# A change to a kernel

A Trainium2 kernel in Tile. Each change is traced through the code before it is run; then its result is given, and at the end why.

## The reference

~~~python
import numpy as np
import jax
import jax.numpy as jnp
def _softmax(x, axis=-1):
    return jax.nn.softmax(x, axis=axis)
def _gelu(x):
    return jax.nn.gelu(x, approximate=True)
def _silu(x):
    return jax.nn.silu(x)
def _sigmoid(x):
    return jax.nn.sigmoid(x)
def _layernorm(x, axis=-1, eps=1e-05):
    m = jnp.mean(x, axis=axis, keepdims=True)
    v = jnp.var(x, axis=axis, keepdims=True)
    return (x - m) / jnp.sqrt(v + eps)
def _scatter_add(tgt, idx, src, axis=0):
    return tgt.at[idx].add(src)
def _segment_sum(src, seg, n):
    return jax.ops.segment_sum(src, seg, n)
kernel_name = 'mk_gnn_preln_d2_gnn_r8_32da44'
def setup_inputs(seed: int=0):
    np.random.seed(seed)
    _w = jnp.asarray
    def _rec_inputs():
        import jax
        import jax.numpy as jnp
        _gk = jax.random.key(seed)
        x = -0.000202 + 1 * jax.random.normal(jax.random.fold_in(_gk, 1), (6250, 64), jnp.float32)
        src = jax.random.randint(jax.random.fold_in(_gk, 2), (200000,), 0, 6250, jnp.int32)
        dst = jax.random.randint(jax.random.fold_in(_gk, 3), (200000,), 0, 6250, jnp.int32)
        _o = jnp.argsort(dst, stable=True)
        src = src[_o]
        dst = dst[_o]
        edge_attr_64 = -8.16379e-05 + 0.999858 * jax.random.normal(jax.random.fold_in(_gk, 12), (200000, 64), jnp.float32)
        return (x, src, dst, edge_attr_64)
    x, src, dst, edge_attr_64 = _rec_inputs()
    def _L0_gnn_setup():
        import jax, jax.numpy as jnp
        import numpy as np
        N_NODES = 12500
        N_EDGES = 150000
        D = 64
        key = jax.random.key(seed)
        k1, k2, k3 = jax.random.split(key, 3)
        x = jax.random.normal(k1, (N_NODES, D), dtype=jnp.float32)
        edge_index = jax.random.randint(k2, (2, N_EDGES), 0, N_NODES, dtype=jnp.int64)
        W = jax.random.normal(k3, (D, D), dtype=jnp.float32) / np.sqrt(D)
        b = jnp.zeros((D,), dtype=jnp.float32)
        return {'x': x, 'edge_index': edge_index, 'W': W, 'b': b}
    _L0_gnn_all = _L0_gnn_setup()
    _L0_gnn_in = {k: v for k, v in _L0_gnn_all.items() if k in ('W', 'b')}
    del _L0_gnn_all
    def _L1_gnn_setup():
        import jax, jax.numpy as jnp
        import numpy as np
        N_NODES = 12500
        N_EDGES = 200000
        D = 64
        def _mlp(x, W1, b1, W2, b2):
            return jnp.dot(jax.nn.relu(jnp.dot(x, W1) + b1), W2) + b2
        key = jax.random.key(seed)
        ks = jax.random.split(key, 12)
        s = lambda fan_in: 1.0 / np.sqrt(fan_in)
        return {'node_x': jax.random.normal(ks[0], (N_NODES, D), jnp.float32), 'edge_x': jax.random.normal(ks[1], (N_EDGES, D), jnp.float32), 'sources': jax.random.randint(ks[2], (N_EDGES,), 0, N_NODES), 'targets': jax.random.randint(ks[3], (N_EDGES,), 0, N_NODES), 'msg_W1': jax.random.normal(ks[4], (3 * D, D), jnp.float32) * s(3 * D), 'msg_b1': jnp.zeros((D,), jnp.float32), 'msg_W2': jax.random.normal(ks[5], (D, D), jnp.float32) * s(D), 'msg_b2': jnp.zeros((D,), jnp.float32), 'upd_W1': jax.random.normal(ks[6], (2 * D, D), jnp.float32) * s(2 * D), 'upd_b1': jnp.zeros((D,), jnp.float32), 'upd_W2': jax.random.normal(ks[7], (D, D), jnp.float32) * s(D), 'upd_b2': jnp.zeros((D,), jnp.float32)}
    _L1_gnn_all = _L1_gnn_setup()
    _L1_gnn_in = {k: v for k, v in _L1_gnn_all.items() if k in ('msg_W1', 'msg_b1', 'msg_W2', 'msg_b2', 'upd_W1', 'upd_b1', 'upd_W2', 'upd_b2')}
    del _L1_gnn_all
    return {'x': x, 'src': src, 'dst': dst, 'edge_attr_64': edge_attr_64, 'L0_gnn_W': _L0_gnn_in['W'], 'L0_gnn_b': _L0_gnn_in['b'], 'L1_gnn_msg_W1': _L1_gnn_in['msg_W1'], 'L1_gnn_msg_b1': _L1_gnn_in['msg_b1'], 'L1_gnn_msg_W2': _L1_gnn_in['msg_W2'], 'L1_gnn_msg_b2': _L1_gnn_in['msg_b2'], 'L1_gnn_upd_W1': _L1_gnn_in['upd_W1'], 'L1_gnn_upd_b1': _L1_gnn_in['upd_b1'], 'L1_gnn_upd_W2': _L1_gnn_in['upd_W2'], 'L1_gnn_upd_b2': _L1_gnn_in['upd_b2']}
def reference(x, src, dst, edge_attr_64, L0_gnn_W, L0_gnn_b, L1_gnn_msg_W1, L1_gnn_msg_b1, L1_gnn_msg_W2, L1_gnn_msg_b2, L1_gnn_upd_W1, L1_gnn_upd_b1, L1_gnn_upd_W2, L1_gnn_upd_b2):
    import jax
    import jax.numpy as jnp
    def _L0_gnn_ref(x, edge_index, W, b):
        import jax, jax.numpy as jnp
        import numpy as np
        N_NODES = 12500
        N_EDGES = 150000
        D = 64
        n = x.shape[0]
        row, col = (edge_index[0], edge_index[1])
        ones = jnp.ones((edge_index.shape[1],), dtype=x.dtype)
        deg = jax.ops.segment_sum(ones, col, num_segments=n) + 1.0
        dis = jax.lax.rsqrt(deg)
        h = x @ W
        norm = dis[row] * dis[col]
        msg = h[row] * norm[:, None]
        agg = jax.ops.segment_sum(msg, col, num_segments=n)
        agg = agg + h * (dis * dis)[:, None]
        out = agg + b
        return x + jax.nn.gelu(out, approximate=False)
    def _L1_gnn_ref(node_x, edge_x, sources, targets, msg_W1, msg_b1, msg_W2, msg_b2, upd_W1, upd_b1, upd_W2, upd_b2):
        import jax, jax.numpy as jnp
        import numpy as np
        N_NODES = 12500
        N_EDGES = 200000
        D = 64
        def _mlp(x, W1, b1, W2, b2):
            return jnp.dot(jax.nn.relu(jnp.dot(x, W1) + b1), W2) + b2
        num_nodes = node_x.shape[0]
        source_x = jnp.take(node_x, sources, axis=0)
        target_x = jnp.take(node_x, targets, axis=0)
        message_in = jnp.concatenate((source_x, target_x, edge_x), axis=1)
        message_x = _mlp(message_in, msg_W1, msg_b1, msg_W2, msg_b2)
        agg = jax.ops.segment_sum(message_x, targets, num_segments=num_nodes)
        update_in = jnp.concatenate((agg, node_x), axis=1)
        return _mlp(update_in, upd_W1, upd_b1, upd_W2, upd_b2)
    edge_index = jnp.stack([src, dst])
    h = jnp.maximum(_layernorm(x, axis=-1), 0.0)
    x = x + _L0_gnn_ref(h, edge_index, L0_gnn_W, L0_gnn_b)
    h = jnp.maximum(_layernorm(x, axis=-1), 0.0)
    x = x + _L1_gnn_ref(h, edge_attr_64, src, dst, L1_gnn_msg_W1, L1_gnn_msg_b1, L1_gnn_msg_W2, L1_gnn_msg_b2, L1_gnn_upd_W1, L1_gnn_upd_b1, L1_gnn_upd_W2, L1_gnn_upd_b2)
    return x
_drawn_inputs = setup_inputs
def setup_inputs(seed=0):
    import zlib
    import numpy as np
    out = dict(_drawn_inputs(seed))
    spreads = {'L0_gnn_b': (0.0, 0.522),
     'L1_gnn_msg_b1': (0.0, 0.1),
     'L1_gnn_msg_b2': (0.0, 0.1),
     'L1_gnn_upd_b1': (0.0, 0.8),
     'L1_gnn_upd_b2': (0.0, 0.606)}
    factors = {}
    for name, (base, spread) in spreads.items():
        noise = np.random.default_rng([zlib.crc32(name.encode()), seed]).standard_normal(out[name].shape)
        drawn = base * np.exp(spread * noise) if base else spread * noise
        out[name] = jnp.asarray(drawn.astype(out[name].dtype))
    for name, factor in factors.items():
        out[name] = (out[name] * factor).astype(out[name].dtype)
    return out
~~~

## The kernel

This version passes the check below. Parts that the changes do not touch are left out, as marked.

~~~python
from contextlib import ExitStack
import concourse.bass as bass
import concourse.tile as tile
from concourse import bass_isa, mybir
from concourse.bass import ds
from concourse.masks import make_identity
from concourse._compat import with_exitstack
F32 = mybir.dt.float32
# ... lines 9 to 14 stand in the diff
PSUM = bass.MemoryType.PSUM
DRAM = bass.MemoryType.DRAM
DVE = mybir.EngineType.DVE
P = 128
# ... lines 19 to 25 stand in the diff
SJ = 28
SE = P * SJ
CAP = 120
RW_ = 72
@with_exitstack
def kernel_body(
    ctx: ExitStack,
    tc: tile.TileContext,
    x: bass.AP,
    src: bass.AP,
    dst: bass.AP,
    edge_attr: bass.AP,
    w0: bass.AP,
    b0: bass.AP,
    mw1: bass.AP,
    mb1: bass.AP,
    mw2: bass.AP,
    mb2: bass.AP,
    uw1: bass.AP,
    ub1: bass.AP,
    uw2: bass.AP,
    ub2: bass.AP,
    out: bass.AP,
):
    nc = tc.nc
    N, D = x.shape
    (E,) = src.shape
    NQ = N // P
    LAST = N - NQ * P
    Q = NQ + 1
    NP = (Q + 1) * P
    C = -(-E // CE)
    TAIL = E - CE
    DONE = ((C - 1) * CE - TAIL) // J
    assert 0 < LAST < P and E > CE and ((C - 1) * CE - TAIL) % J == 0
    EB = NS * SE
    CD = -(-(E - EB) // CE)
    DDONE = (EB + (CD - 1) * CE - TAIL) // J
    assert EB < TAIL and (EB + (CD - 1) * CE - TAIL) % J == 0
    assert RP * RB * RI == E
    NB = -(-(Q * P // G) // P)
    PW = P // (2 * G)
    KA, KB = Q * G, Q * 2 * G
    EPS = 1e-5
    NG = 7
    STEPS = NG + 2
    groups = [(q, min(4, Q - q)) for q in range(0, Q, 4)]
    def reach(e):
        return e * N // E - 48
    order, least_of = [], {}
    taken = ended = 0
    for i in range(1, CD + 1):
        order.append("chunk")
        while taken * CD < NS * STEPS * i:
            order.append("step")
            taken += 1
        s = taken // STEPS
        while ended < len(groups):
            top = sum(groups[ended]) * P
            if i < CD and reach(min(EB + i * CE, TAIL)) < top or s < NS and reach(s * SE) < top:
                break
            if i < CD:
                least_of[NS + i] = top
            if s < NS:
                least_of[s] = top
            order.append("end")
            ended += 1
    order += ["end"] * (len(groups) - ended)
    const = ctx.enter_context(tc.tile_pool(name="const", bufs=1))
    dram = ctx.enter_context(tc.tile_pool(name="dram", bufs=1, space=DRAM))
    def edges(v, c0, c1, e0=0):
        return v[e0 + c0 * CE : e0 + c1 * CE].rearrange("(c p j) -> p c j", p=P, j=J)
    def tail(v):
# ... lines 99 to 104 stand in the diff
    nc.sync.dma_start(dstr, dst.rearrange("(p b i) -> p b i", b=RB, i=RI))
    xs = const.tile([P, Q, D], F32, name="xs")
    nc.vector.memset(xs[:, NQ:, :], 0.0)
    nc.scalar.dma_start(xs[:, :NQ, :], x[: NQ * P].rearrange("(q p) d -> p q d", p=P))
    nc.scalar.dma_start(xs[:LAST, NQ, :], x[NQ * P :])
    w0_sb = const.tile([D, D], F32, name="w0_sb")
    nc.sync.dma_start(w0_sb, w0)
    b0_sb = const.tile([P, D], F32, name="b0_sb")
    nc.sync.dma_start(b0_sb, b0[None, :].to_broadcast([P, D]))
    w1a = const.tile([D, D], F32, name="w1a")
    nc.sync.dma_start(w1a, mw1[:D])
    srcd = const.tile([P, CD, J], I32, name="srcd")
    nc.scalar.dma_start(srcd[:, : CD - 1, :], edges(src, 0, CD - 1, EB))
    nc.scalar.dma_start(srcd[:, CD - 1, :], tail(src))
    def with_bias(name, w, b):
        t = const.tile([D + 1, D], F32, name=name)
# ... lines 121 to 138 left out
    iota = const.tile([P, P], F32, name="iota")
    nc.gpsimd.iota(iota, pattern=[[1, P]], base=0, channel_multiplier=0,
                   allow_small_or_imprecise_dtypes=True)
    iota_h = const.tile([P, P], BF16, name="iota_h")
    nc.vector.tensor_copy(iota_h, iota)
# ... lines 144 to 146 left out
    nc.gpsimd.iota(iota_k, pattern=[[1, KB]], base=1, channel_multiplier=0,
# ... lines 148 to 150 left out
    ones = const.tile([P, P], F32, name="ones")
    nc.vector.memset(ones, 1.0)
    w2u = const.tile([D + 1, D], F32, name="w2u")
    with tc.tile_pool(name="wu", bufs=1) as pool, tc.tile_pool(name="wu_ps", bufs=1, space=PSUM) as psum:
# ... lines 155 to 161 left out
    def layernorm_relu(pool, v, h, n):
        mean = pool.tile([P, n], F32, name="mean")
        nc.vector.tensor_reduce(mean, v, AX.X, ALU.add)
        nc.vector.tensor_scalar(mean, mean, 1.0 / D, None, op0=ALU.mult)
        xc = pool.tile([P, n, D], F32, name="xc")
        nc.vector.tensor_tensor(xc, v, mean[:, :, None].to_broadcast([P, n, D]), ALU.subtract)
        nc.scalar.activation(h, xc, AF.Square)
        var = pool.tile([P, n], F32, name="var")
        nc.vector.tensor_reduce(var, h, AX.X, ALU.add)
        std = pool.tile([P, n], F32, name="std")
        nc.scalar.activation(std, var, AF.Sqrt, bias=eps_sb, scale=1.0 / D)
        rstd = pool.tile([P, n], F32, name="rstd")
        nc.vector.reciprocal(rstd, std)
        nc.vector.scalar_tensor_tensor(h, xc, 0.0, rstd[:, :, None].to_broadcast([P, n, D]),
                                       op0=ALU.max, op1=ALU.mult)
    def bank(psum, bufs=3):
        return psum.tile([P, 512], F32, name="bank", bufs=bufs)
    def feature_major(psum, h, q0, n, bufs=3):
        for i, (q, k) in enumerate(blocks(4, n)):
# ... lines 181 to 186 left out
    def blocks(step, end=Q):
        return [(q, min(step, end - q)) for q in range(0, end, step)]
    xh = kp.tile([P, Q, D], F32, name="xh")
    dis = const.tile([P, Q], F32, name="dis")
    x1 = xs
    hT = const.tile([D + 1, NP], F32, name="hT")
# ... lines 193 to 197 left out
    zero = kp.tile([P, 7 * RW_], F32, name="zero")
# ... lines 199 to 207 left out
    def set_dis(pool, pdeg):
        deg = pool.tile([P, Q], F32, name="deg1")
        nc.vector.tensor_scalar(deg, pdeg, 1.0, None, op0=ALU.add)
        nc.scalar.activation(deg, deg, AF.Sqrt)
        nc.vector.reciprocal(dis, deg)
    def set_gs(psum, gs):
        for q, n in blocks(8):
# ... lines 215 to 218 left out
            nc.vector.tensor_tensor(gs[:, q : q + n, :], ph[:, :n, :],
                                    dis[:, q : q + n, None].to_broadcast([P, n, D]), ALU.mult)
    def node_steps(pool, psum, t, q0, n):
        s = slice(q0, q0 + n)
        nc.vector.tensor_mul(t, t, dis[:, s, None].to_broadcast([P, n, D]))
        nc.vector.tensor_add(t, t, b0_sb[:, None, :].to_broadcast([P, n, D]))
# ... lines 225 to 231 left out
        nc.vector.tensor_reduce(mean, v, AX.X, ALU.add)
        nc.vector.tensor_scalar(mean, mean, 1.0 / D, None, op0=ALU.mult)
        xc = pool.tile([P, 7, D], F32, name="xc")[:, :n]
        nc.vector.tensor_tensor(xc, v, mean[:, :, None].to_broadcast([P, n, D]), ALU.subtract)
# ... lines 236 to 239 left out
        nc.vector.tensor_reduce(var, h, AX.X, ALU.add)
        yield "act"
        std = pool.tile([P, 7], F32, name="std")[:, :n]
        nc.scalar.activation(std, var, AF.Sqrt, bias=eps_sb, scale=1.0 / D)
# ... lines 244 to 246 left out
        nc.vector.scalar_tensor_tensor(h, xc, 0.0, rstd[:, :, None].to_broadcast([P, n, D]),
                                       op0=ALU.max, op1=ALU.mult)
        for q, k in blocks(4, n):
# ... lines 250 to 252 left out
                nc.tensor.transpose(pt[:, i, :], h[:, q + i, :], ident)
            yield "act"
            nc.scalar.copy(hT[:D, (q0 + q) * P : (q0 + q + k) * P],
                           pt[:, :k, :].rearrange("d q p -> d (q p)"))
        yield "pe"
        pn = bank(psum)[:, : n * D].rearrange("p (q d) -> p q d", d=D)
        for i in range(n):
            nc.tensor.matmul(pn[:, i, :], hT[:D, (q0 + i) * P : (q0 + i + 1) * P], w1a,
                             start=True, stop=True)
        yield "act"
        a = pool.tile([P, 7, D], F32, name="a1")[:, :n]
        nc.scalar.copy(a, pn)
        nc.sync.dma_start(table1[q0 * P : (q0 + n) * P, :].rearrange("(q p) d -> p q d", p=P), a)
    key_a = kp.tile([P, NB * P], F32, name="key_a")
    key_b = kp.tile([P, NB * P // 2], F32, name="key_b")
    KS = 8
# ... lines 269 to 274 stand in the diff
    with tc.tile_pool(name="tb", bufs=1) as tb:
        ti = tb.tile([P, 4], I32, name="ti")
        nc.gpsimd.iota(ti[:, :1], pattern=[[0, 1]], base=0, channel_multiplier=1)
        nc.vector.tensor_scalar(ti[:, 1:2], ti[:, :1], KS - 1, None, op0=ALU.bitwise_and)
        nc.vector.tensor_scalar(ti[:, 2:3], ti[:, :1], 3, None, op0=ALU.arith_shift_right)
        tf = tb.tile([P, 3], F32, name="tf")
        nc.vector.tensor_copy(tf[:, :2], ti[:, 1:3])
        nc.vector.tensor_scalar(tf[:, 2:], tf[:, :1], float(KS - 1), None, op0=ALU.is_equal)
        num = tb.tile([P, P], I32, name="num")
        nc.gpsimd.iota(num, pattern=[[1, P]], base=0, channel_multiplier=0)
        nbit = tb.tile([P, KS, P], I32, name="nbit")
        for k in range(KS - 1):
            nc.vector.tensor_scalar(nbit[:, k, :], num, k, 1, op0=ALU.arith_shift_right,
                                    op1=ALU.bitwise_and)
        nc.vector.tensor_tensor(nbit[:, KS - 1, :], num, ti[:, 1:2].to_broadcast([P, P]),
                                ALU.arith_shift_right)
        nc.vector.tensor_scalar(nbit[:, KS - 1, :], nbit[:, KS - 1, :], 1, None,
                                op0=ALU.bitwise_and)
# ... lines 293 to 422 stand in the diff
            nc.gpsimd.memset(t[:, :, KS - 1, :], 1.0)
# ... lines 424 to 444 stand in the diff
                    for to, c in ((e * P, slice(0, P)), (2 * P + e * (GS - P), slice(P, GS))):
                        nc.sync.dma_start(
                            bits_d[b0_ + j].rearrange("w i k s -> (w i) k s")[:, :, to : to + c.stop - c.start],
                            lo[e::2, j, :, c])
            ka = oh.tile([P, 2, P], F32, name="ka", bufs=2)
            nc.vector.scalar_tensor_tensor(ka[:, :n], hi[:, :n, :P], float(G), d4[:, :n, :P],
                                           op0=ALU.mult, op1=ALU.add)
            kb = oh.tile([P, 2, GS - P], F32, name="kb", bufs=2)
            nc.vector.scalar_tensor_tensor(kb[:, :n], hi[:, :n, P:], float(2 * G), d4[:, :n, P:],
                                           op0=ALU.mult, op1=ALU.add)
            nc.vector.tensor_scalar(kb[:, :n], kb[:, :n], odd, None, op0=ALU.add)
            kt = oh.tile([P, 2, 2, P], F16, name="kt", bufs=2)
            nc.vector.scalar_tensor_tensor(kt[:, 0, :n], ka[:, :n], 1.0, ok[:, :n, :P],
                                           op0=ALU.add, op1=ALU.mult)
            for i in range(2):
                c = slice(i * (GS - P), (i + 1) * (GS - P))
                nc.vector.scalar_tensor_tensor(kt[:, 1, :n, c], kb[:, :n], 1.0, ok[:, :n, P:],
                                               op0=ALU.add, op1=ALU.mult)
            for i, to in enumerate((key_a, key_b)):
                pk = psum.tile([P, 2, P], F16, name="pk")
                for j in range(n):
                    nc.tensor.transpose(pk[:, j, :], kt[:, i, j, :], ident_h)
                if i < 1:
                    nc.vector.tensor_copy(to[:, b0_ * P : (b0_ + n) * P],
                                          pk[:, :n].rearrange("p b g -> p (b g)"))
                else:
                    pkv = pk[:, :n].rearrange("p b (g two) -> p (b g) two", two=2)
                    c = slice(b0_ * P // 2, (b0_ + n) * P // 2)
# ... lines 473 to 485 stand in the diff
    at_i = const.tile([1, NS + CD], I32, name="at_i")
    more_i = const.tile([1, 1], I32, name="more_i")
    nc.vector.memset(more_i, 1)
    flag = kp.tile([P, NS + 1], F32, name="flag")
    bits = kp.tile([P, NS, SJ, 2], I32, name="bits")
    hib = kp.tile([P, NS, SJ], BF16, name="hib")
    with tc.tile_pool(name="win", bufs=1) as win, \
         tc.tile_pool(name="win_ps", bufs=1, space=PSUM) as psum:
        dstd = win.tile([P, CD, J], I32, name="dstd")
        nc.sync.dma_start(dstd[:, : CD - 1, :], edges(dst, 0, CD - 1, EB))
        nc.sync.dma_start(dstd[:, CD - 1, :], tail(dst))
        dstb = win.tile([P, NS, SJ], I32, name="dstb")
        srcb = win.tile([P, NS, SJ], I32, name="srcb")
        nc.sync.dma_start(dstb, dst[:EB].rearrange("(s p j) -> p s j", p=P, j=SJ))
        nc.scalar.dma_start(srcb, src[:EB].rearrange("(s p j) -> p s j", p=P, j=SJ))
# ... lines 501 to 508 left out
        base = win.tile([P, NS + CD], F32, name="base")
        nc.vector.tensor_copy(base, pbase)
        nc.vector.tensor_scalar(at_i, base[:1], float(NP - P), 0.0, op0=ALU.min, op1=ALU.max)
        off = win.tile([P, CD, J], F32, name="off")
        nc.vector.tensor_tensor(off, dstd, base[:, NS:, None].to_broadcast([P, CD, J]), ALU.subtract)
        offb = win.tile([P, NS, SJ], F32, name="offb")
        nc.vector.tensor_tensor(offb, dstb, base[:, :NS, None].to_broadcast([P, NS, SJ]),
                                ALU.subtract)
        first = off[:, :, 0:1].to_broadcast([P, CD, J])
        last = off[:, :, J - 1 : J].to_broadcast([P, CD, J])
        nc.vector.tensor_tensor(sel, off, first, ALU.not_equal)
# ... lines 520 to 525 left out
        for i, top_ in least_of.items():
            nc.gpsimd.memset(want[:, i : i + 1], float(top_))
        nc.vector.tensor_tensor(want, base, want, ALU.is_lt)
        nc.vector.tensor_reduce(more[:, 5:], want, AX.X, ALU.max)
        nc.vector.tensor_reduce(more[:, 4:5], third.rearrange("p c j -> p (c j)"), AX.X, ALU.max)
        for i, v in enumerate((off.rearrange("p c j -> p (c j)"),
                               offb.rearrange("p s j -> p (s j)"))):
            nc.vector.tensor_reduce(more[:, i : i + 1], v, AX.X, ALU.max)
            nc.vector.tensor_reduce(more[:, 2 + i : 3 + i], v, AX.X, ALU.min)
        nc.vector.tensor_scalar(more[:, :2], more[:, :2], float(P), None, op0=ALU.is_ge)
        nc.vector.tensor_scalar(more[:, 2:4], more[:, 2:4], 0.0, None, op0=ALU.is_lt)
        nc.vector.tensor_reduce(flag[:, NS:], more, AX.X, ALU.max)
        nc.vector.tensor_reduce(nsel, sel, AX.X, ALU.add)
# ... lines 539 to 542 left out
        nc.vector.tensor_scalar(bits[:, :, :, 0], srcb, P - 1, None, op0=ALU.bitwise_and)
        nc.vector.tensor_scalar(srcb, srcb, 7, None, op0=ALU.arith_shift_right)
        nc.vector.tensor_copy(hib, srcb)
    class General:
        def __init__(self, pool):
            self.dsti = pool.tile([P, C, J], I32, name="dsti", bufs=1)
            self.srci = pool.tile([P, C, J], I32, name="srci", bufs=1)
            nc.sync.dma_start(self.dsti[:, : C - 1, :], edges(dst, 0, C - 1))
            nc.sync.dma_start(self.dsti[:, C - 1, :], tail(dst))
            nc.scalar.dma_start(self.srci[:, : C - 1, :], edges(src, 0, C - 1))
            nc.scalar.dma_start(self.srci[:, C - 1, :], tail(src))
            self.dstf = pool.tile([P, C, J], F32, name="dstf", bufs=1)
            self.rel = pool.tile([P, C, J], F32, name="rel", bufs=1)
            self.at = pool.tile([P, C], F32, name="at", bufs=1)
            self.at_i = pool.tile([1, C], I32, name="at_ig", bufs=1)
            with tc.tile_pool(name="gw", bufs=1) as win:
# ... lines 559 to 561 left out
                nc.vector.tensor_reduce(least, self.dstf, AX.X, ALU.min, negate=True)
                nc.vector.tensor_reduce(most, self.dstf, AX.X, ALU.max)
# ... lines 564 to 567 left out
                nc.vector.tensor_scalar(self.at, nleast, -1.0, None, op0=ALU.mult)
                span = win.tile([P, C], F32, name="span")
                nc.vector.tensor_add(span, amost, nleast)
                widest = win.tile([1, 1], I32, name="widest")
                nc.vector.tensor_reduce(widest, span[:1], AX.X, ALU.max)
                quot = win.tile([1, 1], I32, name="quot")
                nc.vector.tensor_scalar(quot, widest, 7, None, op0=ALU.arith_shift_right)
                passes_sb = pool.tile([1, 1], I32, name="passes_sb", bufs=1)
                nc.vector.tensor_scalar(passes_sb, quot, 1.0, None, op0=ALU.add)
            nc.vector.memset(self.dsti[:DONE, C - 1, :], -1)
            nc.vector.memset(self.dstf[:DONE, C - 1, :], -1.0)
            self.passes = nc.values_load(
                passes_sb[0:1, 0:1], min_val=1, max_val=NP // P + 1,
                skip_runtime_bounds_check_because="it is a span of node numbers / 128 + 1")
        def windows(self):
            nc.vector.tensor_tensor(self.rel, self.dstf,
                                    self.at[:, :, None].to_broadcast([P, C, J]), ALU.subtract)
            nc.vector.tensor_scalar(self.at_i, self.at[:1], float(NP - P), 0.0, op0=ALU.min,
                                    op1=ALU.max)
        def next_windows(self):
            nc.vector.tensor_scalar(self.at, self.at, float(P), None, op0=ALU.add)
    def window_of(at_i, c):
        return nc.values_load(at_i[0:1, c : c + 1], engines=[DVE], min_val=0, max_val=NP - P,
                              skip_runtime_bounds_check_because="it is clamped to this range")
    def one_hot(pool, c, rel):
        m = pool.tile([P, J, P], F32, name="m", bufs=3)
        for j in range(J):
            nc.vector.tensor_scalar(m[:, j, :], iota, rel[:, c, j : j + 1], None, op0=ALU.is_equal)
        return m
    def gather(pool, c, srci, table, bufs=4):
        g = pool.tile([P, J, D], F32, name="g", bufs=bufs)
        for j in range(J):
            nc.gpsimd.indirect_dma_start(
                out=g[:, j, :], out_offset=None, in_=table[:, :],
                in_offset=bass.IndirectOffsetOnAxis(ap=srci[:, c, j : j + 1], axis=0))
        return g
    def section_events(pool, psum, at, pace, placed):
        qs = pool.tile([P, Q, SJ], BF16, name="qs", bufs=1)
        nc.vector.tensor_copy(qs, iota_h[:, :Q, None].to_broadcast([P, Q, SJ]))
# ... lines 607 to 609 left out
        shift = pool.tile([P, 7], I32, name="shift", bufs=1)
        nc.gpsimd.iota(shift, pattern=[[1, 7]], base=0, channel_multiplier=0)
        spare = pool.tile([P, SJ], F32, name="spare", bufs=1)
        nc.gpsimd.iota(spare, pattern=[[P, SJ]], base=CAP * Q, channel_multiplier=1,
                       allow_small_or_imprecise_dtypes=True)
        class Section:
# ... lines 616 to 619 left out
            def mark(self):
                self.has = pool.tile([P, Q, SJ + 1], BF16, name="has", bufs=1)
                nc.vector.tensor_tensor(self.has[:, :, 1:],
                                        hib[:, self.s, None, :].to_broadcast([P, Q, SJ]), qs,
                                        ALU.is_equal)
# ... lines 625 to 631 left out
            def scan(self):
                self.upto = pool.tile([P, Q, SJ + 1], BF16, name="upto", bufs=1)
                nc.vector.tensor_tensor_scan(self.upto.rearrange("p q j -> p (q j)"),
                                             run.rearrange("p q j -> p (q j)"),
                                             self.has.rearrange("p q j -> p (q j)"), 0.0,
                                             op0=ALU.mult, op1=ALU.add)
            def place(self):
                s, upto = self.s, self.upto
                nc.vector.tensor_mul(upto[:, :, 1:], upto[:, :, 1:], self.has[:, :, 1:])
                place = pool.tile([P, SJ], F32, name="place")
                nc.vector.tensor_reduce(place, upto[:, :, 1:].rearrange("p q j -> p j q"), AX.X,
                                        ALU.add)
                nc.vector.tensor_reduce(flag[:, s : s + 1], place, AX.X, ALU.max)
                nc.vector.scalar_tensor_tensor(place, place, float(Q), hib[:, s], op0=ALU.mult,
                                               op1=ALU.add)
# ... lines 647 to 661 left out
            def load(self, j0, n):
                own = edge_attr[self.s * SE : (self.s + 1) * SE].rearrange("(p j) d -> p j d", j=SJ)
# ... lines 664 to 681 left out
            def put(self, j0, n):
                nc.scalar.copy(self.rows[:, j0 : j0 + n, :D], self.py[:, :n])
                for j in range(j0, j0 + n):
                    put = nc.gpsimd.indirect_dma_start(
                        out=sorted_[self.s][:, :], in_=self.rows[:, j, :], in_offset=None,
                        out_offset=bass.IndirectOffsetOnAxis(ap=self.to[:, j : j + 1], axis=0)).ins
# ... lines 688 to 709 left out
    with tc.If(is_bad < 1) as branch:
        with tc.tile_pool(name="cw", bufs=2) as cw, tc.tile_pool(name="cn", bufs=1) as cn, \
             tc.tile_pool(name="c_ps", bufs=2, space=PSUM) as psum:
# ... lines 713 to 725 left out
            def count(n, i, a, ol):
                w, q = divmod(n, NQD)
                pc = psum.tile([P, 2, 512], F32, name="pc")
                for u in range(2):
                    pr = w * PW + q * QP + i + u
                    for e in range(3):
                        key, col, m, name = ((key_a, 2 * pr + e, KA, "cka") if e < 2 else
                                             (key_b, pr, KB, "ckb"))
                        ok = cw.tile([P, m], BF16, name=name, bufs=12 if e < 2 else 6)
# ... lines 735 to 775 left out
            def at(n, engine, f):
# ... lines 777 to 830 left out
            over = cn.tile([P, NS + 1], F32, name="over")
# ... lines 832 to 837 left out
    with branch.Else():
        with tc.tile_pool(name="gen", bufs=1) as gen:
# ... lines 840 to 843 left out
            with tc.tile_pool(name="gen_oh", bufs=3) as oh, \
                 tc.tile_pool(name="gen_ps", bufs=2, space=PSUM) as psum:
                ti = oh.tile([P, C, J], I32, name="ti", bufs=1)
                hi = oh.tile([P, C, J], F32, name="hi", bufs=1)
# ... lines 848 to 852 left out
                pdeg = psum.tile([P, Q], F32, name="pdeg", bufs=1)
                for c in range(C):
                    ol = oh.tile([P, J, P], BF16, name="ol")
                    oq = oh.tile([P, J, Q], BF16, name="oq")
# ... lines 857 to 871 left out
            with tc.tile_pool(name="e0", bufs=1) as pool, \
                 tc.tile_pool(name="e0_ps", bufs=3, space=PSUM) as psum:
# ... lines 874 to 885 left out
            with tc.tile_pool(name="mid", bufs=2) as mid, \
                 tc.tile_pool(name="mid_ps", bufs=2, space=PSUM) as psum:
# ... lines 888 to 928 left out
    with tc.If(is_more < 1) as rows:
        with tc.tile_pool(name="r1", bufs=2) as pool, \
             tc.tile_pool(name="r1_ps", bufs=1, space=PSUM) as psum:
# ... lines 932 to 1024 left out
            def set_code():
                with tc.tile_pool(name="cd", bufs=1) as cd:
# ... lines 1027 to 1060 left out
            def sections():
# ... lines 1062 to 1064 left out
                for s in range(NS):
# ... lines 1066 to 1089 left out
                    for k in range(NG):
                        if s + 1 < NS:
                            load(s + 1, after, k)
                        oh = pool.tile([P, 2, NG, CAP], BF16, name="oh")
                        for t in range(2):
                            for g, n in ((0, 4), (4, 3)):
# ... lines 1096 to 1100 left out
                                nc.scalar.activation(oh[:, t, g : g + n, :], pl[:, :n], AF.Relu,
                                                     bias=six)
# ... lines 1103 to 1143 left out
    with rows.Else():
# ... lines 1145 to 1147 left out
        with tc.tile_pool(name="e1", bufs=2) as pool, \
             tc.tile_pool(name="e1_ps", bufs=1, space=PSUM) as psum:
# ... lines 1150 to 1210 left out
        with tc.tile_pool(name="end", bufs=2) as pool, \
             tc.tile_pool(name="end_ps", bufs=4, space=PSUM) as psum:
# ... lines 1213 to 1218 left out
def kernel(**inputs):
# ... lines 1220 to 1226 left out
    for name in _INS:
        a = _np.ascontiguousarray(inputs[name])
        arrays[f"in_{name}_dram"] = a
        args.append(nc.dram_tensor(f"in_{name}_dram", a.shape, _mybir.dt.from_np(a.dtype), kind="ExternalInput").ap())
    for i, (shape, dtype) in enumerate(_OUTS):
        dt = _mybir.dt.from_np(_np.dtype(dtype))
        args.append(nc.dram_tensor(f"out_{i}_dram", shape, dt, kind="ExternalOutput").ap())
# ... lines 1234 to 1238 left out
~~~

## The check

Each version is built for the chip and then run in the instruction-level simulator with its race detector on. The run must end, and the outputs must be finite and agree with the reference within bounds. A version can fail by a data race, a semaphore race, a deadlock, NaN or inf, wrong values, a read of memory that it has not written, or a refusal by the build. The simulator fills memory that was never written with NaN and refuses most reads of bytes that still belong to an earlier tile. Tile gives a tile its slot at its first write; tiles of one tag take their slots in the order in which the code first writes them, while other ready work may be reordered; a deadlock over slots is found when the kernel is built.

## Change 1, to the kernel above

~~~diff
--- before.py
+++ after.py
@@ -9,6 +9,7 @@
 BF16 = mybir.dt.bfloat16
 F16 = mybir.dt.float16
 I32 = mybir.dt.int32
+I16 = mybir.dt.int16
 AF = mybir.ActivationFunctionType
 ALU = mybir.AluOpType
 AX = mybir.AxisListType
@@ -19,7 +20,6 @@
 J = 8
 CE = P * J
 RP, RB, RI = 125, 16, 100
-RW = 7
 G = 4
 GS = 192
 NS = 22
@@ -99,6 +99,8 @@
         return v[TAIL:E].rearrange("(p j) -> p j", j=J)
     keep = tc.tile_pool(name="keep", bufs=1)
     kp = keep.__enter__()
+    group_pool = tc.tile_pool(name="groups", bufs=1)
+    gp = group_pool.__enter__()
     count_pool = tc.tile_pool(name="cnt", bufs=1)
     cp = count_pool.__enter__()
     dstr = cp.tile([RP, RB, RI], I32, name="dstr")
@@ -269,6 +271,7 @@
     CS = 2 * GS
     bits_d = [dram.tile([4, PW, KS, CS], BF16, name=f"bits{b}") for b in range(NB)]
     table = kp.tile([P, PW, P], BF16, name="table")
+    quarter = gp.tile([P, 4], F32, name="quarter")
     hs = kp.tile([P, Q, 3, D], BF16, name="hs")
     bad_i = kp.tile([1, 1], I32, name="bad_i")
     upper_b = kp.tile([P, P], BF16, name="upper_b")
@@ -293,130 +296,151 @@
         own = tb.tile([P, 2, P], F32, name="own")
         nc.vector.tensor_reduce(own[:, 0, :], nbit[:, : KS - 1, :].rearrange("p k n -> p n k"),
                                 AX.X, ALU.add)
-        nc.vector.tensor_scalar(own[:, 0, :], own[:, 0, :], -2.0, float(KS + 1), op0=ALU.mult,
+        nc.vector.tensor_scalar(own[:, 0, :], own[:, 0, :], -2.0, KS - 1 + 2.0 / 2 ** (KS - 1), op0=ALU.mult,
                                 op1=ALU.add)
         nc.vector.tensor_scalar(own[:, 0, :], own[:, 0, :], tf[:, 2:], None, op0=ALU.mult)
         nc.vector.tensor_scalar(own[:, 1, :], nbit[:, KS - 1, :], 4.0, -2.0, op0=ALU.mult,
                                 op1=ALU.add)
+        part_of = tb.tile([P, 1], I32, name="part_of")
+        nc.vector.tensor_scalar(part_of, ti[:, 1:2], -1.0, 127.0, op0=ALU.mult, op1=ALU.add)
+        nc.vector.tensor_scalar(part_of, part_of, 23, None, op0=ALU.logical_shift_left)
+        nc.vector.tensor_scalar(own[:, 1, :], own[:, 1, :], part_of.bitcast(F32), None, op0=ALU.mult)
         nc.vector.tensor_add(own[:, 0, :], own[:, 0, :], own[:, 1, :])
         pair = tb.tile([P, PW], F32, name="pair")
         nc.vector.tensor_scalar(pair, iota[:, :PW], tf[:, 1:2], None, op0=ALU.is_equal)
         nc.vector.tensor_tensor(table, own[:, :1, :].to_broadcast([P, PW, P]),
                                 pair[:, :, None].to_broadcast([P, PW, P]), ALU.mult)
-    degs = kp.tile([P, Q], F32, name="degs")
-    miss = kp.tile([P, 2], F32, name="miss")
-    with tc.tile_pool(name="oh", bufs=3) as oh, tc.tile_pool(name="d_ps", bufs=1, space=PSUM) as psum:
-        rel = cp.tile([P, RB, RI], BF16, name="rel")
-        nc.vector.memset(rel, -1.0)
-        basef = cp.tile([P, RB], F32, name="basef")
-        nc.vector.memset(basef, float(NP))
-        nc.vector.tensor_copy(basef[:RP], dstr[:, :, 0])
-        relf = cp.tile([RP, RB, RI], F32, name="relf")
-        nc.vector.tensor_tensor(relf, dstr, basef[:RP, :, None].to_broadcast([RP, RB, RI]),
-                                ALU.subtract)
-        nc.vector.tensor_scalar(rel[:RP], relf, -1.0, float(RW), op0=ALU.max, op1=ALU.min)
-        cnt = cp.tile([P, RW, RB], F32, name="cnt")
-        for k in range(RW):
-            eq = oh.tile([P, RB, RI], BF16, name="eq")
-            nc.vector.tensor_scalar(eq, rel, float(k), None, op0=ALU.is_equal)
-            half = oh.tile([P, RB, RI // 2], BF16, name="half")
-            nc.vector.tensor_add(half, eq[:, :, : RI // 2], eq[:, :, RI // 2 :])
-            nc.vector.tensor_reduce(cnt[:, k, :], half, AX.X, ALU.add)
-        nodei = cp.tile([P, RW, RB], I32, name="nodei")
-        for k in range(RW):
-            nc.vector.tensor_scalar(nodei[:, k], basef, float(k), None, op0=ALU.add)
-        ti = cp.tile([P, RW, RB], I32, name="ti")
-        nhi = cp.tile([P, RW, RB], F32, name="nhi")
-        nlo = cp.tile([P, RW, RB], F32, name="nlo")
-        nc.vector.tensor_scalar(ti, nodei, 7, None, op0=ALU.arith_shift_right)
-        nc.vector.tensor_copy(nhi, ti)
-        nc.vector.tensor_scalar(ti, nodei, P - 1, None, op0=ALU.bitwise_and)
-        nc.vector.tensor_copy(nlo, ti)
-        pdeg = psum.tile([P, Q], F32, name="pdeg")
-        n_items = RW * RB
-        for c in range(n_items):
-            k, b = divmod(c, RB)
-            ol = oh.tile([P, P], BF16, name="ol")
-            oq = oh.tile([P, Q], BF16, name="oq")
-            nc.vector.tensor_scalar(ol, iota_h, nlo[:, k, b : b + 1], None, op0=ALU.is_equal)
-            nc.vector.tensor_scalar(oq, iota_h[:, :Q], nhi[:, k, b : b + 1], cnt[:, k, b : b + 1],
-                                    op0=ALU.is_equal, op1=ALU.mult)
-            nc.tensor.matmul(pdeg, ol, oq, start=(c == 0), stop=(c == n_items - 1))
-        nc.vector.tensor_copy(degs, pdeg)
-        out_of = cp.tile([P, 2], F32, name="out_of")
-        nc.vector.memset(out_of, 0.0)
-        flat = relf.rearrange("p b i -> p (b i)")
-        nc.vector.tensor_reduce(out_of[:RP, :1], flat, AX.X, ALU.max)
-        nc.vector.tensor_reduce(out_of[:RP, 1:], flat, AX.X, ALU.min)
-        nc.vector.tensor_scalar(out_of[:, :1], out_of[:, :1], float(RW), None, op0=ALU.is_ge)
-        nc.vector.tensor_scalar(out_of[:, 1:], out_of[:, 1:], 0.0, None, op0=ALU.is_lt)
-        nc.vector.tensor_add(miss[:, 1:], out_of[:, :1], out_of[:, 1:])
+    gstart = gp.tile([P, NB], I32, name="gstart")
+    gsrc = gp.tile([P, NB, GS], I32, name="gsrc")
+    gdst = gp.tile([P, NB, GS], I32, name="gdst")
+    gbase = gp.tile([P, NB], F32, name="gbase")
+    with tc.tile_pool(name="oh", bufs=2) as oh, tc.tile_pool(name="d_ps", bufs=1, space=PSUM) as psum:
+        part_i = cp.tile([P, 4], I32, name="part_i")
+        nc.gpsimd.iota(part_i[:, :1], pattern=[[0, 1]], base=0, channel_multiplier=1)
+        nc.vector.tensor_scalar(part_i[:, 1:2], part_i[:, :1], 31, None, op0=ALU.bitwise_and)
+        nc.vector.tensor_scalar(part_i[:, 2:3], part_i[:, :1], 5, None, op0=ALU.arith_shift_right)
+        part = cp.tile([P, 3], F32, name="part")
+        nc.vector.tensor_copy(part, part_i[:, :3])
+        gb_i = cp.tile([P, NB], I32, name="gb_i")
+        nc.gpsimd.iota(gb_i, pattern=[[G * P, NB]], base=0, channel_multiplier=G)
+        nc.vector.tensor_copy(gbase, gb_i)
+        nc.vector.tensor_scalar(quarter, iota[:, :4], part[:, 2:3], None, op0=ALU.is_equal)
+        low_i = cp.tile([P, P], I32, name="low_i")
+        nc.gpsimd.iota(low_i, pattern=[[1, P]], base=0, channel_multiplier=0)
+        nc.vector.tensor_scalar(low_i, low_i, 31, None, op0=ALU.bitwise_and)
+        low = cp.tile([P, P], BF16, name="low")
+        nc.vector.tensor_copy(low, low_i)
+        ones_b = cp.tile([P, P], BF16, name="ones_b")
+        nc.gpsimd.memset(ones_b, 1.0)
+        fi = cp.tile([RP, 2, RB], I32, name="fi")
+        nc.vector.tensor_scalar(fi[:, 0], dstr[:, :, 0], 2, 31, op0=ALU.arith_shift_right,
+                                op1=ALU.bitwise_and)
+        nc.vector.tensor_scalar(fi[:, 1], dstr[:, :, 0], 7, None, op0=ALU.arith_shift_right)
+        ff = cp.tile([RP, 2, RB], F32, name="ff")
+        nc.vector.tensor_copy(ff, fi)
+        QB = 4 * NB
+        pc1 = psum.tile([P, QB], F32, name="pc1")
+        for b in range(RB):
+            under = oh.tile([RP, P], BF16, name="under", bufs=4)
+            nc.vector.tensor_scalar(under, low[:RP], ff[:, 0, b : b + 1], None, op0=ALU.is_gt)
+            at_q = oh.tile([RP, QB], BF16, name="at_q", bufs=4)
+            nc.vector.tensor_scalar(at_q, iota_h[:RP, :QB], ff[:, 1, b : b + 1], None,
+                                    op0=ALU.is_equal)
+            over_q = oh.tile([RP, QB], BF16, name="over_q", bufs=4)
+            nc.vector.tensor_scalar(over_q, iota_h[:RP, :QB], ff[:, 1, b : b + 1], None,
+                                    op0=ALU.is_gt)
+            nc.tensor.matmul(pc1, under, at_q, start=(b == 0), stop=False)
+            nc.tensor.matmul(pc1, ones_b[:RP], over_q, start=False, stop=(b == RB - 1))
+        c1 = cp.tile([P, NB, 4], F32, name="c1")
+        nc.vector.tensor_tensor(c1, pc1.rearrange("p (b j) -> p b j", j=4),
+                                quarter[:, None, :].to_broadcast([P, NB, 4]), ALU.mult)
+        at = cp.tile([P, NB], F32, name="at_run")
+        nc.vector.tensor_reduce(at, c1, AX.X, ALU.add)
+        nc.vector.tensor_scalar(at, at, float(RI), -float(RI), op0=ALU.mult, op1=ALU.add)
+        nc.vector.tensor_scalar(at, at, 0.0, None, op0=ALU.max)
+        at_i_ = cp.tile([P, NB], I32, name="at_run_i")
+        nc.vector.tensor_copy(at_i_, at)
+        run1 = cp.tile([P, NB, RI], I32, name="run1")
+        fewer = cp.tile([P, NB], F32, name="fewer")
+        for b in range(NB):
+            nc.gpsimd.indirect_dma_start(
+                out=run1[:, b, :], out_offset=None, in_=dst[:, None],
+                in_offset=bass.IndirectOffsetOnAxis(ap=at_i_[:, b : b + 1], axis=0))
+        for b0_, n in blocks(3, NB):
+            s = slice(b0_, b0_ + n)
+            lt = oh.tile([P, 3, RI], F32, name="lt", bufs=2)
+            nc.vector.tensor_tensor(lt[:, :n], run1[:, s],
+                                    gbase[:, s, None].to_broadcast([P, n, RI]), ALU.is_lt)
+            nc.vector.tensor_reduce(fewer[:, s], lt[:, :n], AX.X, ALU.add)
+            nc.vector.tensor_add(fewer[:, s], fewer[:, s], at[:, s])
+            nc.vector.tensor_scalar(gstart[:, s], fewer[:, s], float(E - GS), None, op0=ALU.min)
+        for g, v in ((gdst, dst), (gsrc, src)):
+            for b in range(NB):
+                nc.gpsimd.indirect_dma_start(
+                    out=g[:, b, :], out_offset=None, in_=v[:, None],
+                    in_offset=bass.IndirectOffsetOnAxis(ap=gstart[:, b : b + 1], axis=0))
     count_pool.__exit__(None, None, None)
     with tc.tile_pool(name="pre", bufs=1) as pre, tc.tile_pool(name="oh", bufs=2) as oh, \
          tc.tile_pool(name="pre_ps", bufs=1, space=PSUM) as psum:
-        set_dis(pre, degs)
         upper = pre.tile([P, P], F32, name="upper")
         nc.gpsimd.affine_select(out=upper, in_=ones, pattern=[[1, P]], base=0,
                                 channel_multiplier=-1, compare_op=ALU.is_gt, fill=0.0)
         nc.vector.tensor_copy(upper_b, upper)
-        pst = psum.tile([P, Q], F32, name="pst", bufs=1)
-        nc.tensor.matmul(pst, upper, degs, start=True, stop=True)
-        pto = psum.tile([P, Q], F32, name="pto", bufs=1)
-        nc.tensor.matmul(pto, ones, degs, start=True, stop=True)
-        tot = pre.tile([P, Q], F32, name="tot")
-        nc.vector.tensor_copy(tot, pto)
-        upto = pre.tile([P, Q], F32, name="upto")
-        nc.vector.tensor_tensor_scan(upto, ones[:, :Q], tot, 0.0, op0=ALU.mult, op1=ALU.add)
-        start = pre.tile([P, 4 * NB], F32, name="start")
-        nc.vector.memset(start, float(E))
-        nc.vector.tensor_sub(start[:, :Q], upto, tot)
-        nc.vector.tensor_add(start[:, :Q], start[:, :Q], pst)
-        dpad = pre.tile([P, 4 * NB], F32, name="dpad")
-        nc.vector.memset(dpad, 0.0)
-        nc.vector.tensor_copy(dpad[:, :Q], degs)
-        pick = pre.tile([P, 2, P // G], F32, name="pick")
-        nc.gpsimd.affine_select(out=pick[:, 0], in_=ones[:, : P // G], pattern=[[-G, P // G]],
-                                base=0, channel_multiplier=1, compare_op=ALU.is_equal, fill=0.0)
-        nc.gpsimd.affine_select(out=pick[:, 1], in_=ones[:, : P // G], pattern=[[-G, P // G]],
-                                base=0, channel_multiplier=1, compare_op=ALU.is_ge, fill=0.0)
-        nc.gpsimd.affine_select(out=pick[:, 1], in_=pick[:, 1], pattern=[[G, P // G]],
-                                base=G, channel_multiplier=-1, compare_op=ALU.is_gt, fill=0.0)
-        pgr = psum.tile([P, 2, NB], F32, name="pgr", bufs=1)
-        for r in range(4):
-            rs = slice(32 * r, 32 * r + 32)
-            nc.tensor.matmul(pgr[rs, 0, :], pick[:, 0], start[:, r :: 4], start=True, stop=True)
-            nc.tensor.matmul(pgr[rs, 1, :], pick[:, 1], dpad[:, r :: 4], start=True, stop=True)
-        gstart = pre.tile([P, NB], I32, name="gstart")
-        nc.vector.tensor_scalar(gstart, pgr[:, 0, :], float(E - GS), None, op0=ALU.min)
-        gcount = pre.tile([P, NB], F32, name="gcount")
-        nc.vector.tensor_copy(gcount, pgr[:, 1, :])
-        gsrc = pre.tile([P, NB, GS], I32, name="gsrc")
-        gdst = pre.tile([P, NB, GS], I32, name="gdst")
-        for b in range(NB):
-            for g, v in ((gdst, dst), (gsrc, src)):
-                nc.gpsimd.indirect_dma_start(
-                    out=g[:, b, :], out_offset=None, in_=v[:, None],
-                    in_offset=bass.IndirectOffsetOnAxis(ap=gstart[:, b : b + 1], axis=0))
+        place_i = pre.tile([P, 1], I32, name="place_i")
+        nc.gpsimd.iota(place_i, pattern=[[0, 1]], base=0, channel_multiplier=G)
+        nc.vector.tensor_scalar(place_i, place_i, P - 1, None, op0=ALU.bitwise_and)
+        place = pre.tile([P, G], F32, name="place")
+        for k in range(G):
+            nc.vector.tensor_scalar(place[:, k : k + 1], place_i, float(k), None, op0=ALU.add)
+        pick = pre.tile([P, G, P], F32, name="pick")
+        for k in range(G):
+            nc.vector.tensor_scalar(pick[:, k], iota, place[:, k : k + 1], None, op0=ALU.is_equal)
         h0 = pre.tile([P, Q, D], F32, name="h0")
         layernorm_relu(pre, xs, h0, Q)
         nc.gpsimd.tensor_add(xh, xs, h0)
         feature_major(psum, h0, 0, Q, bufs=1)
         gs = pre.tile([P, Q, D], F32, name="gs")
+        excess = pre.tile([P, NB, G + 2], F32, name="excess")
+        nc.vector.memset(excess[:, :, G + 1], 0.0)
+        less = pre.tile([P, G + 1], F32, name="less")
+        for k in range(G + 1):
+            nc.vector.memset(less[:, k : k + 1], 1.0 - k)
+        d4s = []
+        for b0_, n in blocks(2, NB):
+            s = slice(b0_, b0_ + n)
+            d4 = pre.tile([P, 2, GS], F32, name=f"d4{b0_}")
+            d4s.append(d4)
+            nc.vector.tensor_tensor(d4[:, :n], gdst[:, s], gbase[:, s, None].to_broadcast([P, n, GS]),
+                                    ALU.subtract)
+            nc.vector.tensor_scalar(d4[:, :n], d4[:, :n], -1.0, float(G), op0=ALU.max, op1=ALU.min)
+            for j in range(n):
+                for k in range(G + 1):
+                    over = oh.tile([P, GS], BF16, name="over")
+                    nc.scalar.activation(over, d4[:, j], AF.Relu, bias=less[:, k : k + 1],
+                                         accum_out=excess[:, b0_ + j, k : k + 1])
+        cnt = pre.tile([P, G, NB], F32, name="cnt")
+        first = pre.tile([P, NB, G + 1], F32, name="first")
+        nc.vector.tensor_sub(first, excess[:, :, : G + 1], excess[:, :, 1:])
+        nc.vector.tensor_sub(cnt.rearrange("p k b -> p b k"), first[:, :, :G], first[:, :, 1:])
+        spread = pre.tile([P, G, NB, 4], F32, name="spread")
+        nc.vector.tensor_tensor(spread, cnt[:, :, :, None].to_broadcast([P, G, NB, 4]),
+                                quarter[:, None, None, :].to_broadcast([P, G, NB, 4]), ALU.mult)
+        pdeg = psum.tile([P, 4 * NB], F32, name="pdeg", bufs=1)
+        for k in range(G):
+            nc.tensor.matmul(pdeg, pick[:, k], spread[:, k].rearrange("p b j -> p (b j)"),
+                             start=(k == 0), stop=(k == G - 1))
+        set_dis(pre, pdeg[:, :Q])
         set_gs(psum, gs)
         rest = pre.tile([P, Q, D], F32, name="xc")
         nc.scalar.copy(hs[:, :, 0, :], gs)
         nc.vector.tensor_sub(rest, gs, hs[:, :, 0, :])
         nc.scalar.copy(hs[:, :, 1, :], rest)
         nc.vector.tensor_sub(hs[:, :, 2, :], rest, hs[:, :, 1, :])
-        gbase_i = pre.tile([P, NB], I32, name="gbase_i")
-        nc.gpsimd.iota(gbase_i, pattern=[[G * P, NB]], base=0, channel_multiplier=G)
-        gbase = pre.tile([P, NB], F32, name="gbase")
-        nc.vector.tensor_copy(gbase, gbase_i)
         odd_i = pre.tile([P, 1], I32, name="odd_i")
-        nc.vector.tensor_scalar(odd_i, gbase_i[:, :1], G, None, op0=ALU.bitwise_and)
+        nc.gpsimd.iota(odd_i, pattern=[[0, 1]], base=0, channel_multiplier=G)
+        nc.vector.tensor_scalar(odd_i, odd_i, G, None, op0=ALU.bitwise_and)
         odd = pre.tile([P, 1], F32, name="odd")
         nc.vector.tensor_copy(odd, odd_i)
-        found = pre.tile([P, NB], F32, name="found")
         lows = []
         for i in range(2):
             t = pre.tile([P, 2, KS, GS], BF16, name=f"lows{i}")
@@ -424,21 +448,21 @@
             lows.append(t)
         for b0_, n in blocks(2, NB):
             s = slice(b0_, b0_ + n)
-            d4 = oh.tile([P, 2, GS], F32, name="d4", bufs=2)
-            nc.vector.tensor_tensor(d4[:, :n], gdst[:, s], gbase[:, s, None].to_broadcast([P, n, GS]),
-                                    ALU.subtract)
+            d4 = d4s[b0_ // 2]
             ok = oh.tile([P, 2, GS], F32, name="ok", bufs=2)
             nc.vector.tensor_scalar(ok[:, :n], d4[:, :n], 0.0, None, op0=ALU.is_ge)
             nc.vector.scalar_tensor_tensor(ok[:, :n], d4[:, :n], float(G), ok[:, :n],
                                            op0=ALU.is_lt, op1=ALU.mult)
-            nc.vector.tensor_reduce(found[:, s], ok[:, :n], AX.X, ALU.add)
-            hi = oh.tile([P, 2, GS], I32, name="hi", bufs=2)
+            hi = oh.tile([P, 2, GS], I32, name="hi", bufs=1)
             nc.vector.tensor_scalar(hi[:, :n], gsrc[:, s], 7, None, op0=ALU.arith_shift_right)
+            low = oh.tile([P, 2, GS], I16, name="low", bufs=2)
+            nc.vector.tensor_scalar(low[:, :n], gsrc.bitcast(I16)[:, s, ::2], P - 1, None,
+                                    op0=ALU.bitwise_and)
             lo = lows[b0_ // 2 % 2]
-            li = oh.tile([P, 2, KS - 1, GS], I32, name="li", bufs=1)
+            li = oh.tile([P, 2, KS - 1, GS], I16, name="li", bufs=1)
             for k in range(KS - 1):
-                nc.vector.tensor_scalar(li[:, :n, k, :], gsrc[:, s], k, 1,
-                                        op0=ALU.arith_shift_right, op1=ALU.bitwise_and)
+                nc.vector.tensor_scalar(li[:, :n, k, :], low[:, :n], 1 << k, None,
+                                        op0=ALU.bitwise_and)
             nc.scalar.copy(lo[:, :n, : KS - 1, :], li[:, :n])
             for j in range(n):
                 for e in range(2):
@@ -473,13 +497,12 @@
                     for e in range(2):
                         r = slice(64 * e, 64 * e + 64)
                         nc.vector.tensor_copy(to[r, c], pkv[r, :, e])
-        nc.vector.tensor_sub(found, gcount, found)
-        nc.vector.tensor_reduce(miss[:, :1], found, AX.X, ALU.add)
-        pbad = psum.tile([1, 2], F32, name="pst", bufs=1)
+        miss = pre.tile([P, 1], F32, name="miss")
+        nc.vector.tensor_reduce(miss, cnt.rearrange("p k b -> p (k b)"), AX.X, ALU.add)
+        pbad = psum.tile([1, 1], F32, name="pbad", bufs=1)
         nc.tensor.matmul(pbad, ones[:, :1], miss, start=True, stop=True)
-        bad = pre.tile([1, 1], F32, name="bad")
-        nc.vector.tensor_reduce(bad, pbad, AX.X, ALU.add)
-        nc.vector.tensor_scalar(bad_i, bad, 0.0, None, op0=ALU.is_gt)
+        nc.vector.tensor_scalar(bad_i, pbad, float(E), None, op0=ALU.is_lt)
+    group_pool.__exit__(None, None, None)
     sel = const.tile([P, CD, J], F32, name="sel")
     nsel = const.tile([P, CD], F32, name="nsel")
     ends = const.tile([P, 2, CD], F32, name="ends")
~~~

### Trace

1. Hunks in order.
 - Constants: `I16` added, `RW` removed.
 - Pools: `gp` ("groups") opened between `kp` and `cp`.
 - `quarter` [P,4] in `gp`.
 - `own`/`table`: a new constant, and a per-row scale `part_of` built by bitcast.
 - Degree histogram (`rel`, `cnt`, `pdeg`, `degs`, `miss`) removed. A search for group starts replaces it (`pc1`, `run1`, `gstart`), and the gathers of `gdst`/`gsrc` move there.
 - `pre`: scan and `pgr` removed. Counts now come from `activation(..., accum_out=...)`, `spread`, `pick`, and a new PSUM tile `pdeg`.
 - `d4` moves to seven `pre` tiles. `li` becomes I16 and keeps bits in place, `hi` has bufs=1, `low` is new.
 - The bad flag is `pbad < E`, then `group_pool` exits.

2. Sizes: N=6250, NQ=48, Q=49, NP=6400, NB=ceil(49*32/128)=13, QB=52, PW=16, KS=8. Runs: 125*16=2000 of 100 edges.

3. Pool nesting. Enter order is keep, groups, cnt; `tb`, `oh` and `d_ps` open and close inside. `cnt` exits, `pre`/`oh`/`pre_ps` open and close, then `group_pool.__exit__` runs. This is last-in first-out. `gstart`, `gsrc`, `gdst`, `gbase` and `quarter` all sit in `gp` and are last read in `pre`, before that exit.

4. Is the new table still paired with the new bits? `li` holds `low & (1 << k)`, so b*2^k for k=0..6. `part_of` is (127-k)<<23, read as F32: 2^-k. So row k of `own[:, 1]` is ±2*2^-k and the product is ±2*b as before. For k=7, `num` >> 7 is 0, so the row is -2*2^-7 = -1/64. `own[:, 0]` there is 7+1/64-2*pop, and the sum is 7-2*pop. The old form gave 9-2*pop-2, the same number. All the values that `table` and `lows` hold, including 64 in `lows`, are exact in BF16. `lows` row 7 stays 1.0 by the memset. The pair agrees.

5. Integer forms. `part_of` is first written as -k+127 (120..127) into I32; 127<<23 fits a positive int32. `gsrc.bitcast(I16)[:, s, ::2]` takes the low half of each word; src < 6250 fits in it, and `& 127` gives bits 0..6. The Vector engine's raw-bit mode is exact on 16-bit streams by the Trainium skill's DVE operand page. The bitcast reads bytes that the gather wrote to the same tile; the Tile access history has to follow the view, and no printed line contradicts that.

6. Is the start search right? `pc1[m, q]` adds (m&31 > group of first)*(q == tile of first), plus (q > tile of first), over all 2000 runs. With `quarter` keeping j = m>>5, this is the number of runs whose first destination lies in an earlier group than node 512b+4m. For m=0, b=0: count 0, at = -100, clamped to 0. In the middle, (c-1)*100 is the last run that starts below. At the end, c=2000 gives 199900, and 199900+100=200000 ends inside dst.

7. Then `fewer` is at plus the elements of that run below `gbase`; the next run begins at or above it, so this is the exact lower bound. `gstart` is clamped to 199808, and 199808+192=200000. A clamped window shows earlier nodes as d4=-1, and groups past N (up to 6652) yield only -1. No out-of-bounds gather follows.

8. Accumulation group in `pc1`: start only at b=0 on the first matmul, then False; both write the same 52 columns on all 128 partitions. Only this group uses `d_ps`, so no other first matmul clears its bits. `under`, `at_q` and `over_q` are [125,..] BF16 with `ones_b[:RP]` matching; iota up to 51 is exact. The count 2000 is exact in fp32.

9. First writers. `part_i` columns 0,1,2 are written and `[:, :3]` read. `run1` is filled for each b by a gather. `c1`, `at` and `fewer` are each fully written, `fewer` in blocks 3,3,3,3,1. `ff` covers 125 partitions and is read only through [RP] operands. `blocks` is defined above this place.

10. Could `excess` contain unwritten data? Columns 0..4 are written by `accum_out` for every b (blocks of 2, last n=1, index 12), column 5 by memset. The Trainium skill describes the accumulator output as the sum along the free dim. That it starts fresh per instruction is not stated, and a reference check would expose the opposite; the fp32 target with a fresh sum is what the formula needs.

11. Counting. excess[k] = sum of relu(d4+1-k), d4 clipped to [-1,4]. The first difference is the number with d4>=k. For k=4 it is relu(d-3)-0, which is 1 at d=4, right. `cnt[k]` is the number with d4==k, k=0..3. `over` in BF16 holds at most 5, and the sum is fp32.

12. Degrees. `pick[p,k,m]` is 1 where m = (4p & 127)+k; `spread` puts the count in column 4b+(p>>5). Node 512b+4p+k is tile 4b+(p>>5), lane 4(p&31)+k. These match, each output element receives one term per node, and `pdeg[:, :Q]` is read by the Vector engine, which may read PSUM. `set_dis` runs before `set_gs`, so `dis` has its writer.

13. Does clipping d4 harm `ka`/`kb`? Both are multiplied by `ok`, which is d4>=0 and d4<4; clipping leaves those values unchanged. `d4s[b0_ // 2]` for b0_=0..12 gives 0..6, seven entries, under distinct names d40..d412, so no slot is wanted twice.

14. Bad flag: the total of `cnt` is E when every group fits its 192 edges (mean 128, deviation about 11). The 128-term sum of integers up to 200000 is exact, and `is_lt` yields 0. The old run-width flag guarded the removed histogram only.

15. PSUM: `pre_ps` loses pst, pto and pgr and gains pdeg and pbad, one bank fewer. `d_ps` holds one.

16. SBUF in the `pre` phase. Gains: d4 tiles 7*1536=10752 B, `pick` 2048, `spread` 832, `excess` 312, `over` 768, `low` 1536. Losses: old d4 3072, li 5376, hi 1536, and about 1 KiB of scan tiles. The net is near +5 KiB. gsrc and gdst (9984 B each) only change pool. The full total cannot be formed, as const and kp lines are left out; the large printed tiles stay around 200 KiB, so a refusal for space remains open.

17. The printed lines forecast a pass. The riskiest new access is the pair of `accum_out` and the bitcast views, closed by the full coverage of `excess` in step 10 and the exact-bit arithmetic in steps 4 and 5. The remaining doubt is space at the build.

Verdict before the run: it passes the check (chance of passing: 75 in 100).

### Result

The version passed the check. It also gave the right result on a Trainium2 chip.

## Why change 1 passed

A near version gave wrong values:

~~~text
output 0 (6250, 64): relative error 6.167e-01 (under 2e-2 is asked for); farthest at (4730, 13): 41.44901657104492 for 0.933444082736969
~~~

From that version to this one:

~~~diff
--- before.py
+++ after.py
@@ -297,5 +297,5 @@
         nc.vector.tensor_reduce(own[:, 0, :], nbit[:, : KS - 1, :].rearrange("p k n -> p n k"),
                                 AX.X, ALU.add)
-        nc.vector.tensor_scalar(own[:, 0, :], own[:, 0, :], -2.0, float(KS + 1), op0=ALU.mult,
+        nc.vector.tensor_scalar(own[:, 0, :], own[:, 0, :], -2.0, KS - 1 + 2.0 / 2 ** (KS - 1), op0=ALU.mult,
                                 op1=ALU.add)
         nc.vector.tensor_scalar(own[:, 0, :], own[:, 0, :], tf[:, 2:], None, op0=ALU.mult)
~~~

It could most easily have broken in the bit match. The bits now stay in place (`1 << k`), so `part_of` scales each row of `own[:, 1, :]` by 2^-k. That scaling also reaches row 7, where `num` shifted by 7 is 0: its -2 becomes -1/64. The constant must follow: `KS - 1 + 2.0 / 2 ** (KS - 1)` is 7 + 1/64, so row 7 is 7 - 2·pop, what 9 - 2 - 2·pop gave before. A matching number then scores 7, and each differing bit takes off 2.

The near version kept `float(KS + 1)` beside the scaled rows. In `own`, row 7 was 9 - 1/64 - 2·pop; the BF16 `table` cannot hold that value exactly for every number, so a match scored about 9 and one wrong bit about 7. The lines that fill `pl` and set `six` are left out; the Relu with `bias=six` should read these scores, with `six` likely -6. A match would then weigh about 3 instead of 1, and a neighbour one bit off about 1 instead of 0. That fits the message: finite values, relative error 6.167e-01, 41.449 for 0.933. The rule comes from the code's arithmetic; the message names no line.

The trace in hindsight. The forecast was right. Step 4 decided it: it recounted row 7 as 7+1/64-2*pop-1/64 and found the old sum, which is exactly what the near version breaks. One clause is false: step 3 says that `gstart` is last read in `pre`, but the gathers in the `oh`/`d_ps` block before `count_pool.__exit__` are its last readers. That is earlier still than the exit of `group_pool`, so the conclusion of step 3 stands. Step 16's "around 200 KiB" was a guess over left-out tiles, and step 5 took the tracking of the bitcast view on trust. The run settles both doubts, along with step 10's question whether `accum_out` starts fresh. Step 17 named `accum_out` and the bitcast views as riskiest, though the constant of step 4 was the point that the near version lost.

To carry over. When a change rescales the rows of a table to fit operands of new size, recompute every additive constant in rows that the scaling also touches, and check the score of a match and of a one-bit mismatch.
